# A change to a kernel

A Trainium2 kernel in raw Bass. Each change is traced through the code before it is run; then its result is given, and at the end why.

## The inputs

The reference program's inputs, by name, type and shape:

~~~text
L0_attn_x: float32 [4, 1024, 1024]
L0_attn_wq_w: float32 [1024, 1024]
L0_attn_wq_b: float32 [1024]
L0_attn_wk_w: float32 [1024, 256]
L0_attn_wk_b: float32 [256]
L0_attn_wv_w: float32 [1024, 256]
L0_attn_wv_b: float32 [256]
L0_attn_wo_w: float32 [1024, 1024]
L0_attn_wo_b: float32 [1024]
L0_ffn_router_w: float32 [4, 1024]
L0_ffn_A: float32 [4, 16, 1024]
L0_ffn_B: float32 [4, 1024, 16]
L0_c: float32 [4, 1024]
L0_wmod: float32 [1024, 6144]
~~~

## The kernel

This version passes the check below. Parts that the changes do not touch are left out, as marked.

~~~python
from contextlib import ExitStack
from dataclasses import dataclass
from typing import Any
import concourse.bass as bass
from concourse import mybir
ALU = mybir.AluOpType
ACT = mybir.ActivationFunctionType
F32 = mybir.dt.float32
F32R = mybir.dt.float32r
BF16 = mybir.dt.bfloat16
AX_X = mybir.AxisListType.X
P = 128
EPS = 1e-5
GATE_FLOOR = 0.25
def is_int(i, value):
    return isinstance(i, int) and i == value
# ... lines 17 to 26 stand in the diff
    s_ready: Any
    max_done: Any
    m_turned: Any
    m_hi_done: Any
    m_lo_done: Any
    m_in: Any
# ... lines 33 to 38 stand in the diff
    S = NTOK // NB
    KT = D // P
    NKV = w_k.shape[1]
    HD = 32
    REP = D // NKV
    G = NKV // HD
    E = 4
# ... lines 46 to 49 left out
    assert S == 2 * BLK and REP * HD == P and KT == 8 and NBLK == 8 and G == 8
    NIT = NB * G
    q_hi_d = nc.dram_tensor("q_hi_d", (NIT, P, S), F32, kind="Internal").ap()
    q_lo_d = nc.dram_tensor("q_lo_d", (NIT, P, S), F32, kind="Internal").ap()
    k_hi_d = nc.dram_tensor("k_hi_d", (NIT * HD, S), F32, kind="Internal").ap()
    k_lo_d = nc.dram_tensor("k_lo_d", (NIT * HD, S), F32, kind="Internal").ap()
    v_d = nc.dram_tensor("v_d", (NIT, P, S // P, HD), F32, kind="Internal").ap()
    att_d = nc.dram_tensor("att_d", (NIT, P, S), F32, kind="Internal").ap()
    mod_raw_d = nc.dram_tensor("mod_raw_d", (4, NB, D), F32, kind="Internal").ap()
    mod_gate_d = nc.dram_tensor("mod_gate_d", (4, NB, D), F32, kind="Internal").ap()
    with ExitStack() as whole:
        def keep(name, shape, dt):
            return whole.enter_context(nc.sbuf_tensor(name, shape, dt))
        def sem(name):
            return whole.enter_context(nc.semaphore(name))
# ... lines 65 to 80 stand in the diff
        project(nc, x, w_q, w_k, w_v, b_q, b_k, b_v, c_t, w_mod, ident_in, ident,
                q_hi_d, q_lo_d, k_hi_d, k_lo_d, v_d, mod_raw_d, mod_gate_d, ahead, q_at, k_at, m_at)
        wo_hi = keep("wo_hi", [P, KT, D], F32R)
        wo_at = nc.sbuf_base
        wo_lo = keep("wo_lo", [P, KT, D], F32R)
        assert nc.sbuf_base == wo_at + KT * D * 4
        wo_f = nc.alloc_sbuf_tensor_at("wo_f", [P, KT, D], F32, offset=wo_at)
        attend(nc, w_o, ident, wo_hi, wo_lo, wo_f, q_hi_d, q_lo_d, k_hi_d, k_lo_d, v_d, att_d, ahead, two_sum)
        finish(nc, x, b_o, lora_in, lora_out, earlier_in, ident, wo_hi, wo_lo, att_d, mod_raw_d, mod_gate_d, out,
               s_ps, q_at, k_at)
def project(nc, x, w_q, w_k, w_v, b_q, b_k, b_v, c_t, w_mod, ident_in, ident,
            q_hi_d, q_lo_d, k_hi_d, k_lo_d, v_d, mod_raw_d, mod_gate_d, ahead, q_at, k_at, m_at):
    NTOK, D = x.shape
    NB = c_t.shape[2]
    KT = D // P
    NKV = w_k.shape[1]
    KVT = NKV // P
    HD = 32
    G = NKV // HD
# ... lines 100 to 103 left out
    QG, KG, VG = KT, KVT, BLK // P
# ... lines 105 to 116 left out
    MODULATE = {-1: [("rows", 0)], 3: [("mod", 0), ("rows", 1)], 11: [("mod", 1)]}
# ... lines 118 to 171 left out
    with ExitStack() as ctx:
        def sb(name, shape, dt):
            return ctx.enter_context(nc.sbuf_tensor(name, shape, dt))
        def sem(name):
            return ctx.enter_context(nc.semaphore(name))
# ... lines 177 to 206 left out
        m_ps = ahead.s_ps[:, 1, 0:512]
# ... lines 208 to 241 left out
        with nc.Block() as block:
            @block.sync
            def _(sp):
# ... lines 245 to 250 left out
                sp.dma_start(ident[:, :], ident_in).then_inc(small_in, 16)
# ... lines 252 to 254 left out
                def load(item):
# ... lines 256 to 270 left out
                    else:
                        ch = item[1]
                        rows = slice((ch % KT) * P, (ch % KT + 1) * P)
                        if ch < KT:
                            sp.dma_start(stage[:, slot, :], w_q[rows, :]).then_inc(stage_in[slot], 16)
                        else:
                            sp.dma_start(stage[:, slot, 0:NKV], w_k[rows, :]).then_inc(stage_in[slot], 16)
                            sp.dma_start(stage[:, slot, NKV:2 * NKV], w_v[rows, :]).then_inc(stage_in[slot], 16)
# ... lines 279 to 285 left out
                def do(i, b, par, evs, vec):
                    cols = slice(par * BLK, (par + 1) * BLK)
                    for ev in evs:
                        if ev == ("fetch", 0) and is_int(i, 0):
                            pass
                        elif ev[0] == "w":
                            if ev[1] + SLOTS < W_CHUNKS:
                                load(("w", ev[1] + SLOTS))
                        elif ev[0] == "fetch":
                            fetch(i * 2 + (2 + ev[1]))
                        elif ev[0] == "group" and ev[1] < QK:
                            g = ev[1]
                            if g < QG:
                                dst_hi = q_hi_d.rearrange("i p s -> (i p) s")
                                dst_lo = q_lo_d.rearrange("i p s -> (i p) s")
                                rows = bass.ds(b * (G * P) + g * P, P)
                            else:
                                dst_hi, dst_lo = k_hi_d, k_lo_d
                                rows = bass.ds(b * (G * HD) + (g - QG) * P, P)
                            sp.wait_ge(o_hi_done, i * QK + (g + 1))
                            sp.dma_start(dst_hi[rows, cols], o_hi[:, g % 2, :].bitcast(F32)).then_inc(qk_out[g % 2], 16)
                            sp.wait_ge(o_lo_done, i * QK + (g + 1))
                            sp.dma_start(dst_lo[rows, cols], o_lo[:, g % 2, :].bitcast(F32)).then_inc(qk_out[g % 2], 16)
                        elif ev[0] == "group":
# ... lines 310 to 312 left out
                            sp.dma_start(dst, v_f[:, v % 2, :].rearrange("p (i c) -> p i c", c=HD))\
                              .then_inc(v_out[v % 2], 16)
                        elif ev[0] == "pairs":
# ... lines 316 to 318 left out
                            for row, src in ((0, k_hi_d), (1, k_hi_d), (2, k_lo_d)):
                                sp.dma_start(ahead.k_st[row * HD:(row + 1) * HD, 0, :].bitcast(F32), src[0:HD, :])\
                                  .then_inc(ahead.k_in[0], 16)
                            for pair in range(3):
                                for row, src in ((0, q_hi_d), (1, q_lo_d), (2, q_hi_d)):
                                    sp.dma_start(ahead.q_st[row * HD:(row + 1) * HD, pair, :, :].bitcast(F32),
# ... lines 325 to 335 stand in the diff
                            sp.wait_ge(stage_used, vec * (2 * SLOTS) + (MOD_CHUNKS + ev[1] * SLOTS))
                            for s in range(SLOTS):
                                sp.dma_start(stage[:, s, :],
                                             w_mod_t[:, ev[1] * SLOTS + s, bass.ds(vec * D + 2 * D, D)])\
                                  .then_inc(stage_in[s], 16)
                        elif ev == ("mod", 1):
# ... lines 342 to 351 left out
            def _(act):
                act.wait_ge(small_in, 80)
                nc.scalar.activation(ce[:, :, :], cs[:, :, :], ACT.Exp, scale=-1.0).then_inc(c_exp, 1)
# ... lines 355 to 360 left out
                def do(i, b, par, evs, vec):
                    for ev in evs:
                        if ev[0] == "stats":
                            half = i * 2 + (2 + ev[1])
                            act.wait_ge(stats_done, half + 1)
                            nc.scalar.activation(std[:, :], mv[:, :, 1], ACT.Sqrt, bias=eps[:, 0:1])\
                              .then_inc(std_done, 1)
# ... lines 368 to 375 stand in the diff
                            hf, kt = ev[1:]
                            tile = tile_at(i, hf, kt)
                            if kt == 0 and hf == 0 and not is_int(i, -1):
# ... lines 379 to 382 left out
                        elif ev[0] == "group" and ev[1] < QK:
# ... lines 384 to 390 left out
            def _(pool):
                def weights(ch):
                    slot, kt = slot_of(("w", ch)), ch % KT
                    pool.wait_ge(w_hi_done, ch + 1)
                    nc.gpsimd.tensor_tensor(w_lo[:, kt, D:NW], stage[:, slot, 0:NW - D],
                                            w_hi[:, kt, D:NW].bitcast(F32),
                                            ALU.subtract).then_inc(wkv_lo_done, 1)
                def do(i, b, par, evs, vec):
                    for ev in evs:
                        if ev[0] == "turn":
# ... lines 401 to 404 left out
                            nc.gpsimd.tensor_tensor(h_lo[1 - par][:, kt, cols], h_f[:, bank_at(i, hf, kt), :],
                                                    h_hi[1 - par][:, kt, cols].bitcast(F32), ALU.subtract)\
                              .then_inc(h_lo_done, 1)
                        elif ev[0] == "w" and ev[1] >= KT:
                            weights(ev[1])
                        elif ev[0] == "group" and ev[1] < QK:
                            g = ev[1]
                            pool.wait_ge(o_hi_done, i * QK + (g + 1))
                            nc.gpsimd.tensor_tensor(o_lo[:, g % 2, :], o_f[:, g % 2, :],
                                                    o_hi[:, g % 2, :].bitcast(F32), ALU.subtract)\
# ... lines 415 to 418 left out
            def _(dve):
# ... lines 420 to 425 left out
                nc.vector.tensor_tensor(cr[:, :, :], cs[:, :, :], ce[:, :, :], ALU.mult).then_inc(c_step, 1)
# ... lines 427 to 429 left out
                def do(i, b, par, evs, vec):
                    for ev in evs:
# ... lines 432 to 470 left out
                        elif ev[0] == "w" and ev[1] < KT:
                            ch = ev[1]
                            dve.wait_ge(w_hi_done, ch + 1)
                            nc.vector.tensor_tensor(w_lo[:, ch, 0:D], stage[:, slot_of(ev), :],
                                                    w_hi[:, ch, 0:D].bitcast(F32), ALU.subtract)\
                              .then_inc(wq_lo_done, 1)
                        elif ev[0] == "turn":
# ... lines 478 to 484 left out
                            nc.vector.tensor_scalar(h_f[:, bank, :], t_ps[:, bank, 0:HALF],
                                                    scale1[:, kt, bass.ds(at, 1)], shift[:, kt, bass.ds(at, 1)],
                                                    ALU.mult, ALU.add).then_inc(h_ready, 1)
                        elif ev[0] == "group":
# ... lines 489 to 501 left out
                        elif ev[0] == "scores":
                            e = ev[1]
                            if e == 0:
                                nc.vector.memset(ahead.k_st[3 * HD:3 * HD + 2, :, :].bitcast(F32), 1.0)
                            dve.wait_ge(ahead.s_ready, e + 1)
                            nc.vector.tensor_reduce(ahead.mx[:, e // 16, e % 16:e % 16 + 1], ahead.s_ps[:, e % 2, :],
# ... lines 508 to 516 stand in the diff
                            nc.vector.tensor_copy(mrow[:, :], m_ps[:, 0:HALF]).then_inc(row_step, 1)
                            dve.wait_ge(row_step, vec * 3 + 1)
                            nc.vector.tensor_scalar(mmax[:, :], mrow[:, :], GATE_FLOOR, None, ALU.max)
# ... lines 520 to 522 left out
                            nc.vector.scalar_tensor_tensor(mmax[:, :], mrow[:, :], 0.0, mmax[:, :], ALU.is_ge, ALU.mult)
                            nc.vector.scalar_tensor_tensor(mmin[:, :], mrow[:, :], 0.0, mmin[:, :], ALU.is_lt, ALU.mult)\
# ... lines 525 to 530 left out
            def _(pe):
                pe.wait_ge(c_done, 1)
                def modulate(c, kt):
# ... lines 534 to 536 left out
                    for j in range(4):
                        last = nc.tensor.matmul((m_ps, m1_ps)[c][32 * j:32 * j + 32, 0:HALF], c_rep[:, kt, :],
# ... lines 539 to 541 left out
                def first_groups(kt):
                    pe.wait_ge(h_lo_done, 2 * kt + 2)
                    pe.wait_ge(wq_lo_done, kt + 1)
                    for g in range(OBANKS):
                        for n, (h, w) in enumerate(((h_hi, w_hi), (h_hi, w_lo), (h_lo, w_hi))):
# ... lines 547 to 550 left out
                def do(i, b, par, evs, vec):
                    for ev in evs:
                        if ev[0] == "turn":
# ... lines 554 to 559 left out
                            for t in range(HT):
                                last = nc.tensor.transpose(t_ps[:, bank_at(i, hf, kt), t * P:(t + 1) * P],
                                                           normed(i, hf)[:, t, kt * P:(kt + 1) * P], ident[:, :])
                            last.then_inc(turned, 1)
                        elif ev == ("modulate", 0):
                            for kt in range(KT):
                                modulate(0, kt)
                        elif ev[0] == "modulate":
                            modulate(1, ev[2])
                        elif ev[0] == "shift":
                            c = ev[1]
                            pe.wait_ge(mod_step, 3 * c + 1)
                            for part in range(2):
                                last = nc.tensor.transpose((m_ps, m1_ps)[c][:, (2 + part) * P:(3 + part) * P],
                                                           o_f[:, 0, (2 * c + part) * P:(2 * c + part + 1) * P],
                                                           ident[:, :])
                            last.then_inc(mod_step, 1)
                        elif ev[0] == "first":
                            first_groups(ev[1])
                        elif ev[0] == "scores":
                            e = ev[1]
                            pair, jj, t = e // 16, e // KT % 2, e % KT
                            if e == 0:
                                pe.wait_ge(row_ready, NB)
                                pe.wait_ge(ahead.k_in[0], 48)
                            if e % 16 == 0:
# ... lines 586 to 603 stand in the diff
                            g = ev[1]
                            if g == 0:
                                pe.wait_ge(h_lo_done, i * (2 * KT) + 2 * KT)
# ... lines 607 to 610 left out
                            for kt in range(KT):
                                for n, (h, w) in enumerate(((h_hi, w_hi), (h_hi, w_lo), (h_lo, w_hi))):
# ... lines 613 to 622 left out
                        elif ev[0] == "mod":
                            part = ev[1]
                            if part == 0 and not (is_int(vec, 0)):
                                pe.wait_ge(row_ready, vec)
                            for s in range(SLOTS):
                                pe.wait_ge(stage_in[s], vec * 32 + (stage_base[s] + 16 * (part + 1)))
                                for j in range(4):
                                    last = nc.tensor.matmul(m_ps[32 * j:32 * j + 32, 0:HALF],
                                                            c_rep[:, part * SLOTS + s, :],
                                                            stage[:, s, j * HALF:(j + 1) * HALF],
                                                            start=(part == 0 and s == 0),
                                                            stop=(part == 1 and s == SLOTS - 1))
# ... lines 635 to 638 left out
def attend(nc, w_o, ident, wo_hi, wo_lo, wo_f, q_hi_d, q_lo_d, k_hi_d, k_lo_d, v_d, att_d, ahead, two_sum):
    NIT, _, S = q_hi_d.shape
    HD = 32
    REP = P // HD
    KT = w_o.shape[0] // P
    D = w_o.shape[1]
    SCALE = float(HD) ** -0.5
    QW = 512
    NQW = S // QW
    HEADS = REP // NQW
    NPAIR = NIT * REP // HEADS
    NKT = S // P
    STEPS = NKT
    TILES = STEPS * REP
    STACK = 3 * HD
    ROWS = STACK + 2
    QR = 4
    NS = HEADS * NKT
    ADDED = (0, 1, 2, 5, 6, 7)
    SUMS = len(ADDED) - 1
    LATE = (6, 7)
    TWO = 3
    TWO_STEPS = (5, 6, 7)
# ... lines 662 to 668 stand in the diff
    START_STEPS = [3, 3, 2, 2, 2, 2, 2, 2]
    assert sum(START_STEPS) == len(START_PLAN)
    STEADY_PLAN = [(1, e) for e in range(NS // 2, NS)] + [(2, e) for e in range(NS // 2)]
    def below(i, value):
        return isinstance(i, int) and i < value
    def beside(pair, slot, s):
        if is_int(pair, 0):
            at = sum(START_STEPS[:s])
            part = START_PLAN[at:at + START_STEPS[s]]
        else:
            part = STEADY_PLAN[2 * s:2 * s + 2]
        return [(pair + by, (slot + by) % QR, e) for by, e in part
                if not isinstance(pair, int) or pair + by < NPAIR]
    with ExitStack() as ctx:
        def sb(name, shape, dt):
            return ctx.enter_context(nc.sbuf_tensor(name, shape, dt))
        def ps(name, shape):
# ... lines 686 to 692 stand in the diff
        ones = sb("ones", [P, HD], F32)
        num_sb = sb("num_sb", [P, 2, QW], F32)
        den_t = sb("den_t", [P, QW // 32, 32], F32)
        rden_c = sb("rden_c", [P, QW // 32], F32)
        rden = sb("rden", [P, QW], F32)
        a_sb = sb("a_sb", [P, 2, QW], F32)
# ... lines 699 to 705 stand in the diff
        wo_in = [sem(f"wo_in{k}") for k in range(2)]
        wo_hi_done = sem("wo_hi_done")
        consts = sem("consts")
# ... lines 709 to 718 left out
        den_taken = sem("den_taken")
# ... lines 720 to 722 left out
        def pairs(eng, do):
            for pair in range(QR):
                do(pair, pair, pair // 2)
            with eng.Fori(1, NPAIR // QR - 1) as n:
                for slot in range(QR):
                    do(n * QR + slot, slot, n * 2 + slot // 2)
            for pair in range(NPAIR - QR, NPAIR):
                do(pair, pair % QR, pair // 2)
        with nc.Block() as block:
            @block.sync
            def _(sp):
                def load_q(pair, slot):
                    for row, src in ((0, q_hi_d), (1, q_lo_d), (2, q_hi_d)):
                        sp.dma_start(q_st[row * HD:(row + 1) * HD, slot, :, :].bitcast(F32),
                                     src.rearrange("i (j d) s -> (i j) d s", d=HD)[bass.ds(pair * HEADS, HEADS)]
                                     .rearrange("j d s -> d j s")).then_inc(q_in[slot], 16)
                def load_k(it, u):
                    for row, src in ((0, k_hi_d), (1, k_hi_d), (2, k_lo_d)):
                        sp.dma_start(k_st[row * HD:(row + 1) * HD, u, :].bitcast(F32), src[bass.ds(it * HD, HD), :])\
                          .then_inc(k_in[u], 16)
                def load_v(it, u):
# ... lines 744 to 754 stand in the diff
                        sp.dma_start(att_d.rearrange("i p s -> (i p) s")[bass.ds(pair * (HEADS * HD), HEADS * HD),
                                                                         h * QW:(h + 1) * QW],
                                     a_sb[h * HEADS * HD:(h + 1) * HEADS * HD, par, :]).then_inc(a_out[par], 16)
# ... lines 758 to 761 left out
                def do(pair, slot, it):
                    u = slot // 2
                    if is_int(pair, 1):
                        for part in range(2):
                            ks = slice(part * KT // 2, (part + 1) * KT // 2)
                            sp.dma_start(wo_f[:, ks, :], w_o.rearrange("(k p) n -> p k n", p=P)[:, ks])\
                              .then_inc(wo_in[part], 16)
                    if not below(pair, 1):
# ... lines 770 to 772 left out
                    if below(pair, NPAIR - QR + 1) or not isinstance(pair, int):
                        load_q(pair + (QR - 1), (slot + QR - 1) % QR)
                    if slot % 2 == 1 and not is_int(it, NIT - 1):
                        if not below(pair, 2):
                            sp.wait_ge(num_done, (pair - 1) * STEPS)
                        load_v(it + 1, 1 - u)
                    if not below(pair, 2):
                        store(pair - 2, slot % 2)
                    if not is_int(pair, NPAIR - 1):
                        put_max(pair + 1, (slot + 1) % QR)
                pairs(sp, do)
                store(NPAIR - 2, NPAIR % 2)
                store(NPAIR - 1, (NPAIR - 1) % 2)
                for u in range(2):
                    sp.wait_ge(a_out[u], 16 * NQW * NPAIR // 2)
            @block.gpsimd
            def _(pool):
                nc.gpsimd.memset(ones[:, :], 1.0).then_inc(consts, 1)
                def join(pair, par):
                    pool.wait_ge(sum_done, pair * SUMS + SUMS)
                    pool.wait_ge(two_done, pair * REP + REP)
# ... lines 794 to 797 left out
                def do(pair, slot, it):
                    if not below(pair, 1):
                        join(pair - 1, (slot - 1) % 2)
                    total = p_sum[:, slot % 2, :, :]
                    for n, kt in enumerate(ADDED[1:]):
                        if is_int(pair, NPAIR - 1) and kt in LATE:
                            continue
                        pool.wait_ge(exp_done, pair * TILES + (kt * REP + REP))
                        if n == 0:
                            if not below(pair, 2):
# ... lines 808 to 813 left out
                        if kt == DIVIDE_AFTER and not below(pair, 2):
                            divide(pair - 2, slot % 2)
                def divide(pair, par):
                    pool.wait_ge(rden_step, pair * 2 + 2)
                    pool.wait_ge(num_taken, pair + 1)
                    if not below(pair, 2):
                        pool.wait_ge(a_out[par], (pair - par) * (8 * NQW))
                    nc.gpsimd.tensor_tensor(a_sb[:, par, :], rden[:, :], num_sb[:, par, :], ALU.mult).then_inc(a_ready, 1)
                pairs(pool, do)
                divide(NPAIR - 2, NPAIR % 2)
                divide(NPAIR - 1, (NPAIR - 1) % 2)
            @block.scalar
            def _(act):
# ... lines 827 to 837 stand in the diff
                        act.wait_ge(a_ready, pair - 1)
                    nc.scalar.copy(num_sb[:, par, :], num_ps[:, :]).then_inc(num_taken, 1)
                def do(pair, slot, it):
                    for s in range(STEPS):
                        if not below(pair, 1):
# ... lines 843 to 845 left out
                            else:
                                act.wait_ge(two_done, (pair - 1) * REP + REP)
                        if isinstance(pair, int) and s in SPLIT_AT.get(pair, {}):
                            split(SPLIT_AT[pair][s])
                        for c in range(REP):
                            act.wait_ge(st_ready, pair * TILES + (s * REP + c + 1))
                            nc.scalar.activation(p_t[:, s, c, :], st_ps[:, c % 2, :], ACT.Exp, scale=SCALE)\
# ... lines 853 to 860 stand in the diff
            def _(dve):
                def maximum(pair, slot, e):
                    if e == 0 and not below(pair, 2):
                        dve.wait_ge(m_turned, pair - 1)
# ... lines 865 to 876 stand in the diff
                        dve.wait_ge(joined, pair * 16)
                    nc.vector.tensor_reduce(two_sum[:, c, :], p_t[:, TWO:TWO + 2, c, :].rearrange("p s q -> p q s"),
                                            AX_X, ALU.add).then_inc(two_done, 1)
                def divide(pair, piece):
                    if piece == 0:
                        dve.wait_ge(sum_used, pair + 1)
                        if is_int(pair, NPAIR - 1):
                            dve.wait_ge(two_used, 1)
                        nc.vector.transpose(den_t[:, :, :].rearrange("p c r -> p (c r)"), den_ps[:, :])\
                          .then_inc(den_taken, 1)
                    elif piece == 1:
                        dve.wait_ge(den_taken, pair + 1)
                        nc.vector.reciprocal(rden_c[:, :], den_t[:, :, 0]).then_inc(rden_step, 1)
                    else:
                        dve.wait_ge(rden_step, pair * 2 + 1)
                        if not below(pair, 1):
# ... lines 893 to 895 left out
                def split(k):
                    dve.wait_ge(wo_hi_done, k + 1)
# ... lines 898 to 909 stand in the diff
                            maximum(*item)
                        if is_int(pair, NPAIR - 1):
                            split(s)
                pairs(dve, do)
                add_two(NPAIR - 1, REP - 1)
                for pair in (NPAIR - 2, NPAIR - 1):
# ... lines 916 to 918 left out
            def _(pe):
                pe.wait_ge(consts, 1)
                def entry(pair, slot, e, n):
                    if e == 0 and n == 0:
                        pe.wait_ge(q_in[slot], (pair - slot) * (48 // QR) + 48)
                        if slot % 2 == 0:
                            pe.wait_ge(k_in[slot // 2], (pair - slot) * (48 // QR) + 48)
                    if n == 0 and not (is_int(pair, 0) and e < 2):
                        pe.wait_ge(max_done, pair * NS + (e - 1))
                    jj, t = e // NKT, e % NKT
                    part = nc.tensor.matmul(s_ps[:, e % 2, n * QW:(n + 1) * QW],
                                            q_st[0:STACK, slot, jj, t * P:(t + 1) * P],
                                            k_st[0:STACK, slot // 2, n * QW:(n + 1) * QW],
# ... lines 932 to 951 stand in the diff
                def add_num(pair, slot, s):
                    pe.wait_ge(exp_done, pair * TILES + (s * REP + REP))
                    if s == 0:
                        if slot % 2 == 0:
                            pe.wait_ge(v_in[slot // 2], (pair - slot) * (16 // QR) + 16)
                        if not below(pair, 1):
                            pe.wait_ge(num_taken, pair)
                    for c in range(REP):
                        last = nc.tensor.matmul(num_ps[c * HD:(c + 1) * HD, :], v_sb[:, slot // 2, s, :],
                                                p_t[:, s, c, :], start=s == 0, stop=s == NKT - 1)
                    last.then_inc(num_done, 1)
                def add_sum(pair, par):
                    last = is_int(pair, NPAIR - 1)
                    if last:
                        pe.wait_ge(sum_done, pair * SUMS + SUMS - len(LATE))
# ... lines 967 to 976 stand in the diff
                    done.then_inc(sum_used, 1)
                def add_two(pair):
                    pe.wait_ge(two_done, pair * REP + REP)
                    for c in range(REP):
                        nc.tensor.matmul(den_ps[c * HD:(c + 1) * HD, :], ones[:, :], two_sum[:, c, :],
                                         start=False, stop=False)
                    for kt in LATE:
                        for c in range(REP):
                            done = nc.tensor.matmul(den_ps[c * HD:(c + 1) * HD, :], ones[:, :], p_t[:, kt, c, :],
                                                    start=False, stop=kt == LATE[-1])
                    done.then_inc(two_used, 1)
                def after(pair, slot, s):
                    return (pair, slot, s + 1) if s < STEPS - 1 else (pair + 1, (slot + 1) % QR, 0)
                def do(pair, slot, it):
                    for s in range(STEPS):
                        before = (pair, slot, s - 1) if s else (pair - 1, (slot - 1) % QR, STEPS - 1)
                        if not (below(pair, 1) and s == 0):
# ... lines 994 to 1001 stand in the diff
                        coming = after(pair, slot, s)
                        last = is_int(pair, NPAIR - 1) and s == STEPS - 1
# ... lines 1004 to 1016 left out
                add_num(NPAIR - 1, QR - 1, STEPS - 1)
                add_sum(NPAIR - 1, (NPAIR - 1) % 2)
                add_two(NPAIR - 1)
def finish(nc, x, b_o, lora_in, lora_out, earlier_in, ident, wo_hi, wo_lo, att_d, mod_raw_d, mod_gate_d, out,
           s_ps, q_at, k_at):
    NTOK, D = x.shape
    KT = D // P
    NB = mod_raw_d.shape[1]
    G = att_d.shape[0] // NB
    E = 4
# ... lines 1027 to 1033 left out
    with ExitStack() as ctx:
        def sb(name, shape, dt):
            return ctx.enter_context(nc.sbuf_tensor(name, shape, dt))
        def at(name, shape, dt, offset):
            return nc.alloc_sbuf_tensor_at(name, shape, dt, offset=offset)
        def ps(name, shape):
            return ctx.enter_context(nc.psum_tensor(name, shape, F32))
        def sem(name):
            return ctx.enter_context(nc.semaphore(name))
# ... lines 1043 to 1134 left out
        with nc.Block() as block:
# ... lines 1136 to 1184 left out
            def _(pool):
                def do(slot, b, t):
                    now = tile_of(slot, b, t, 0)
                    if now:
# ... lines 1189 to 1191 left out
                        nc.gpsimd.tensor_tensor(a_lo[:, u, :, :], a_f[:, u, :, :], a_hi[:, u, :, :].bitcast(F32),
                                                ALU.subtract).then_inc(a_lo_done, 1)
# ... lines 1194 to 1200 left out
                    if isinstance(slot, int) and 2 <= slot < 2 + NB:
# ... lines 1202 to 1207 left out
                        nc.gpsimd.tensor_tensor(up_lo[0:ER, bb, :], up_f[0:ER, :], up_hi[0:ER, bb, :].bitcast(F32),
                                                ALU.subtract).then_inc(up_step, 1)
# ... lines 1210 to 1212 left out
            def _(act):
                def do(slot, b, t):
# ... lines 1215 to 1231 left out
                    if now:
# ... lines 1233 to 1235 left out
                        for kt in range(KT):
                            last = nc.scalar.activation(h_t[:, tt % 2, kt, :], t_ps[:, kt * P:(kt + 1) * P],
                                                        ACT.Identity, bias=batch(shift2, bb)[:, kt:kt + 1],
                                                        scale=batch(scale2, bb)[:, kt:kt + 1])
# ... lines 1240 to 1251 left out
            def _(dve):
# ... lines 1253 to 1259 left out
                def do(slot, b, t):
                    now = tile_of(slot, b, t, 2)
                    if now:
# ... lines 1263 to 1269 left out
                        nc.vector.tensor_tensor(xs, xs, batch(ga, bb), ALU.mult).then_inc(ln_step, 1)
# ... lines 1271 to 1298 left out
                    if mids:
# ... lines 1300 to 1311 left out
                        rows = logit.unsqueeze(2).broadcast_to([P, E, E])
# ... lines 1313 to 1316 left out
                        nc.vector.tensor_scalar(low[:, :], logit, top[:, 0:1], None, ALU.subtract).then_inc(low_ready, 1)
# ... lines 1318 to 1459 left out
~~~

## The check

Each version is built for the chip and then run in the instruction-level simulator with its race detector on. The run must end, and the outputs must be finite and agree with the reference within bounds. A version can fail by a data race, a semaphore race, a deadlock, NaN or inf, wrong values, a read of memory that it has not written, or a refusal by the build. The simulator fills memory that was never written with NaN and refuses most reads of bytes that still belong to an earlier tile.

## Change 1, to the kernel above

~~~diff
--- before.py
+++ after.py
@@ -17,10 +17,11 @@
 @dataclass
 class Ahead:
     q_st: Any
+    q_f: Any
     k_st: Any
     mx: Any
-    m_hi: Any
-    m_lo: Any
+    m_parts: Any
+    m_t: Any
     s_ps: Any
     q_in: Any
     k_in: Any
@@ -33,6 +34,10 @@
     qk_out: Any
     v_out: Any
 AHEAD = 22
+def put_row(sp, q_f, slot, m_t, landed):
+    rows = q_f[96:98, slot, :, :].rearrange("h j (t b r) -> h b (j t) r", b=4, r=32)
+    for b in range(4):
+        sp.dma_start(rows[:, b, :, :], m_t[32 * b:32 * b + 32, :]).then_inc(landed, 16)
 def adaln_block(nc, x, w_q, w_k, w_v, w_o, b_q, b_k, b_v, b_o, lora_in, lora_out, c_t, w_mod, ident_in, earlier_in, out):
     NTOK, D = x.shape
     NB = c_t.shape[2]
@@ -65,16 +70,18 @@
         ident = keep("ident", [P, P], F32)
         q_at = -(-nc.sbuf_base // 32) * 32
         q_st = keep("q_st", [3 * HD + 2, 4, 2, S], F32R)
+        q_f = nc.alloc_sbuf_tensor_at("q_f", [3 * HD + 2, 4, 2, S], F32, offset=q_at)
         k_at = q_at + 8 * S * 4
         k_st = keep("k_st", [3 * HD + 2, 2, S], F32R)
         two_sum = keep("two_sum", [P, 4, 512], F32)
         m_at = k_at + 2 * S * 4 + 4 * 512 * 4
-        m_hi = keep("m_hi", [16, P], F32R)
-        m_lo = keep("m_lo", [16, P], F32R)
-        assert nc.sbuf_base == m_at + 2 * P * 4
+        m_parts = keep("m_parts", [P, 32], F32R)
+        m_t = keep("m_t", [P, 32], F32)
         mx = keep("mx", [P, 2, 16], F32)
+        keep("c_room", [P, 160], F32)
+        assert nc.sbuf_base == m_at + 8 * 32 * 4
         s_ps = whole.enter_context(nc.psum_tensor("s_ps", [P, 2, S], F32))
-        ahead = Ahead(q_st, k_st, mx, m_hi, m_lo, s_ps, [sem(f"q_in{u}") for u in range(4)],
+        ahead = Ahead(q_st, q_f, k_st, mx, m_parts, m_t, s_ps, [sem(f"q_in{u}") for u in range(4)],
                       [sem(f"k_in{u}") for u in range(2)], sem("s_ready"), sem("max_done"), sem("m_turned"),
                       sem("m_hi_done"), sem("m_lo_done"), sem("m_in"),
                       [sem(f"qk_out{s}") for s in range(2)], [sem(f"v_out{s}") for s in range(2)])
@@ -325,11 +332,8 @@
                                                  src.rearrange("i (j d) s -> (i j) d s", d=HD)[2 * pair:2 * pair + 2]
                                                  .rearrange("j d s -> d j s")).then_inc(ahead.q_in[pair], 16)
                         elif ev[0] == "negate":
-                            sp.wait_ge(ahead.m_lo_done, 1)
-                            for n, part in enumerate((ahead.m_hi, ahead.m_lo)):
-                                sp.dma_start(ahead.q_st[3 * HD + n:3 * HD + n + 1, 0, :, :].bitcast(F32)
-                                             .rearrange("o j s -> o (j s)"), part[:, :].bitcast(F32))\
-                                  .then_inc(ahead.m_in, 16)
+                            sp.wait_ge(ahead.m_turned, 1)
+                            put_row(sp, ahead.q_f, 0, ahead.m_t, ahead.m_in)
                         elif ev[0] == "rows":
                             if ev == ("rows", 0) and is_int(vec, 0):
                                 sp.wait_ge(wkv_lo_done, KT)
@@ -368,8 +372,8 @@
                         elif ev[0] == "w":
                             weights(ev[1])
                         elif ev[0] == "negate":
-                            act.wait_ge(ahead.m_turned, 1)
-                            nc.scalar.activation(ahead.m_hi[:, :], ahead.s_ps[0:16, 0, 0:P], ACT.Copy, scale=-1.0)\
+                            act.wait_ge(ahead.max_done, 16)
+                            nc.scalar.activation(ahead.m_parts[:, 0:16], ahead.mx[:, 0, :], ACT.Copy, scale=-1.0)\
                               .then_inc(ahead.m_hi_done, 1)
                             nc.scalar.activation(std[:, 0:1], eps[:, 0:1], ACT.Exp)
                         elif ev[0] == "turn":
@@ -508,9 +512,11 @@
                                                     AX_X, ALU.max).then_inc(ahead.max_done, 1)
                         elif ev[0] == "negate":
                             dve.wait_ge(ahead.m_hi_done, 1)
-                            nc.vector.scalar_tensor_tensor(ahead.m_lo[:, :], ahead.s_ps[0:16, 0, 0:P], -1.0,
-                                                           ahead.m_hi[:, :].bitcast(F32), ALU.mult, ALU.subtract)\
-                              .then_inc(ahead.m_lo_done, 1)
+                            nc.vector.scalar_tensor_tensor(ahead.m_parts[:, 16:32], ahead.mx[:, 0, :], -1.0,
+                                                           ahead.m_parts[:, 0:16].bitcast(F32), ALU.mult,
+                                                           ALU.subtract).then_inc(ahead.m_lo_done, 1)
+                            dve.wait_ge(ahead.m_lo_done, 1)
+                            nc.vector.transpose(ahead.m_t[:, :], ahead.m_parts[:, :].bitcast(F32)).then_inc(ahead.m_turned, 1)
                         elif ev == ("mod", 1):
                             dve.wait_ge(stage_used, vec * (2 * SLOTS) + (MOD_CHUNKS + 2 * SLOTS))
                             dve.wait_ge(row_out, vec * (16 * 8))
@@ -586,18 +592,12 @@
                                 pe.wait_ge(ahead.q_in[pair], 48)
                             if e >= 2:
                                 pe.wait_ge(ahead.max_done, e - 1)
-                            if e == AHEAD - 2:
-                                pe.wait_ge(ahead.m_lo_done, 1)
                             for n in range(2):
                                 last = nc.tensor.matmul(ahead.s_ps[:, e % 2, n * BLK:(n + 1) * BLK],
                                                         ahead.q_st[0:3 * HD, pair, jj, t * P:(t + 1) * P],
                                                         ahead.k_st[0:3 * HD, 0, n * BLK:(n + 1) * BLK],
                                                         start=True, stop=True)
                             last.then_inc(ahead.s_ready, 1)
-                        elif ev[0] == "negate":
-                            pe.wait_ge(ahead.max_done, AHEAD - 3)
-                            nc.tensor.matmul(ahead.s_ps[0:16, 0, 0:P], ahead.mx[:, 0, :], ident[:, :],
-                                             start=True, stop=True).then_inc(ahead.m_turned, 1)
                         elif ev[0] == "group" and is_int(i, 0) and ev[1] < OBANKS:
                             pass
                         elif ev[0] == "group":
@@ -662,7 +662,7 @@
     SUM_STEP = 7
     DIVIDE_STEPS = (1, 2, 3)
     DIVIDE_AFTER = 2
-    TURN_STEP = 5
+    NEGATE_STEP = 4
     SPLIT_AT = {1: {2: 0, 4: 1, 6: 2}, 2: {2: 3, 4: 4, 6: 5}, 3: {2: 6, 4: 7}}
     assert KT == NKT and NS == 16 and sorted(ADDED + (TWO, TWO + 1)) == list(range(NKT))
     START_PLAN = [(1, e) for e in range(AHEAD - NS, NS)] + [(2, e) for e in range(NS // 2)]
@@ -686,7 +686,7 @@
             return ctx.enter_context(nc.psum_tensor(name, shape, F32))
         def sem(name):
             return ctx.enter_context(nc.semaphore(name))
-        q_st, k_st, mx, m_hi, m_lo, s_ps = ahead.q_st, ahead.k_st, ahead.mx, ahead.m_hi, ahead.m_lo, ahead.s_ps
+        q_st, k_st, mx, m_parts, m_t, s_ps = ahead.q_st, ahead.k_st, ahead.mx, ahead.m_parts, ahead.m_t, ahead.s_ps
         v_sb = sb("v_sb", [P, 2, NKT, HD], F32)
         p_t = sb("p_t", [P, NKT, REP, QW], F32)
         p_sum = sb("p_sum", [P, 2, REP, QW], F32)
@@ -699,7 +699,6 @@
         st_ps = ps("st_ps", [P, 2, QW])
         num_ps = ps("num_ps", [P, QW])
         den_ps = ps("den_ps", [P, QW])
-        m_ps = den_ps[0:NS, 0:P]
         q_in, k_in, s_ready, max_done = ahead.q_in, ahead.k_in, ahead.s_ready, ahead.max_done
         m_turned, m_hi_done, m_lo_done, m_in = ahead.m_turned, ahead.m_hi_done, ahead.m_lo_done, ahead.m_in
         v_in = [sem(f"v_in{u}") for u in range(2)]
@@ -744,11 +743,8 @@
                     sp.dma_start(v_sb[:, u, :, :], v_d.rearrange("i p t c -> (i p) t c")[bass.ds(it * P, P)])\
                       .then_inc(v_in[u], 16)
                 def put_max(pair, slot):
-                    sp.wait_ge(m_lo_done, pair + 1)
-                    for n, part in enumerate((m_hi, m_lo)):
-                        sp.dma_start(q_st[STACK + n:STACK + n + 1, slot, :, :].bitcast(F32)
-                                     .rearrange("o j s -> o (j s)"), part[:, :].bitcast(F32))\
-                          .then_inc(m_in, 16)
+                    sp.wait_ge(m_turned, pair + 1)
+                    put_row(sp, ahead.q_f, slot, m_t, m_in)
                 def store(pair, par):
                     sp.wait_ge(a_ready, pair + 1)
                     for h in range(NQW):
@@ -827,11 +823,10 @@
                 def split(k):
                     act.wait_ge(wo_in[k // (KT // 2)], 16)
                     nc.scalar.copy(wo_hi[:, k, :], wo_f[:, k, :]).then_inc(wo_hi_done, 1)
-                def max_hi(pair):
-                    act.wait_ge(m_turned, pair + 1)
-                    if not is_int(pair, 0):
-                        act.wait_ge(m_in, pair * 32)
-                    nc.scalar.activation(m_hi[:, :], m_ps, ACT.Copy, scale=-1.0).then_inc(m_hi_done, 1)
+                def max_hi(pair, slot):
+                    act.wait_ge(max_done, pair * NS + NS)
+                    act.wait_ge(m_turned, pair)
+                    nc.scalar.activation(m_parts[:, 0:NS], mx[:, slot % 2, :], ACT.Copy, scale=-1.0).then_inc(m_hi_done, 1)
                 def take_num(pair, par):
                     act.wait_ge(num_done, pair * STEPS + STEPS)
                     if not below(pair, 2):
@@ -853,8 +848,8 @@
                               .then_inc(exp_done, 1)
                             if c == 1 and s == 0 and not below(pair, 1):
                                 take_num(pair - 1, (slot - 1) % 2)
-                            if c == 1 and s == TURN_STEP and not is_int(pair, NPAIR - 1):
-                                max_hi(pair + 1)
+                            if c == REP - 1 and s == NEGATE_STEP and not is_int(pair, NPAIR - 1):
+                                max_hi(pair + 1, (slot + 1) % QR)
                 pairs(act, do)
                 take_num(NPAIR - 1, (NPAIR - 1) % 2)
             @block.vector
@@ -865,12 +860,15 @@
                     dve.wait_ge(s_ready, pair * NS + (e + 1))
                     nc.vector.tensor_reduce(mx[:, slot % 2, e:e + 1], s_ps[:, e % 2, :], AX_X, ALU.max)\
                       .then_inc(max_done, 1)
-                def max_lo(pair):
+                def max_lo(pair, slot):
                     dve.wait_ge(m_hi_done, pair + 1)
-                    if not is_int(pair, 0):
-                        dve.wait_ge(m_in, pair * 32)
-                    nc.vector.scalar_tensor_tensor(m_lo[:, :], m_ps, -1.0, m_hi[:, :].bitcast(F32), ALU.mult,
-                                                   ALU.subtract).then_inc(m_lo_done, 1)
+                    nc.vector.scalar_tensor_tensor(m_parts[:, NS:2 * NS], mx[:, slot % 2, :], -1.0,
+                                                   m_parts[:, 0:NS].bitcast(F32), ALU.mult, ALU.subtract)\
+                      .then_inc(m_lo_done, 1)
+                def turn_max(pair):
+                    dve.wait_ge(m_lo_done, pair + 1)
+                    dve.wait_ge(m_in, pair * 64)
+                    nc.vector.transpose(m_t[:, :], m_parts[:, :].bitcast(F32)).then_inc(m_turned, 1)
                 def add_two(pair, c):
                     dve.wait_ge(exp_done, pair * TILES + ((TWO + 1) * REP + c + 1))
                     if c == 0 and not below(pair, 1):
@@ -898,12 +896,14 @@
                     nc.vector.tensor_tensor(wo_lo[:, k, :], wo_f[:, k, :], wo_hi[:, k, :].bitcast(F32), ALU.subtract)
                 def do(pair, slot, it):
                     for s in range(STEPS):
-                        if s == TURN_STEP + 1 and not is_int(pair, NPAIR - 1):
-                            max_lo(pair + 1)
+                        if s == NEGATE_STEP + 1 and not is_int(pair, NPAIR - 1):
+                            max_lo(pair + 1, (slot + 1) % QR)
                         if s == 0 and not below(pair, 1):
                             add_two(pair - 1, REP - 1)
                         if s in TWO_STEPS:
                             add_two(pair, TWO_STEPS.index(s))
+                        if s == NEGATE_STEP + 1 and not is_int(pair, NPAIR - 1):
+                            turn_max(pair + 1)
                         if s in DIVIDE_STEPS and not below(pair, 2):
                             divide(pair - 2, DIVIDE_STEPS.index(s))
                         for item in beside(pair, slot, s):
@@ -932,20 +932,12 @@
                                             start=True, stop=True)
                     if n == NQW - 1:
                         part.then_inc(s_ready, 1)
-                def turn_max(pair, slot):
-                    pe.wait_ge(max_done, pair * NS + NS)
-                    if is_int(pair, 1):
-                        pe.wait_ge(m_lo_done, 1)
-                    elif not below(pair, 3):
-                        pe.wait_ge(den_taken, pair - 2)
-                    nc.tensor.matmul(m_ps, mx[:, slot % 2, :], ident[:, :], start=True, stop=True)\
-                      .then_inc(m_turned, 1)
                 def scores(pair, slot, s, c):
                     h, jj = c // HEADS, c % HEADS
                     if not (below(pair, 1) and s == 0 and c < 2):
                         pe.wait_ge(exp_done, pair * TILES + (s * REP + c - 1))
                     if s == 0 and c == 0:
-                        pe.wait_ge(m_in, pair * 32 + 32)
+                        pe.wait_ge(m_in, pair * 64 + 64)
                     nc.tensor.matmul(st_ps[:, c % 2, :], k_st[:, slot // 2, s * P:(s + 1) * P],
                                      q_st[:, slot, jj, h * QW:(h + 1) * QW], start=True, stop=True)\
                       .then_inc(st_ready, 1)
@@ -967,10 +959,8 @@
                         pe.wait_ge(den_taken, NPAIR - 1)
                     else:
                         pe.wait_ge(joined, pair * 16 + 16)
-                        if is_int(pair, NPAIR - 2):
-                            pe.wait_ge(den_taken, NPAIR - 2)
-                        else:
-                            pe.wait_ge(m_lo_done, pair + 3)
+                        if not below(pair, 1):
+                            pe.wait_ge(den_taken, pair)
                     for c in range(REP):
                         done = nc.tensor.matmul(den_ps[c * HD:(c + 1) * HD, :], ones[:, :], p_sum[:, par, c, :],
                                                 start=True, stop=not last)
@@ -994,8 +984,6 @@
                             add_num(*before)
                         if s == SUM_STEP and not below(pair, 1):
                             add_sum(pair - 1, (slot - 1) % 2)
-                        if s == TURN_STEP and not is_int(pair, NPAIR - 1):
-                            turn_max(pair + 1, (slot + 1) % QR)
                         scores(pair, slot, s, 2)
                         scores(pair, slot, s, 3)
                         halves = [(item, n) for item in beside(pair, slot, s) for n in range(NQW)]
~~~

### Trace

1. The diff, hunk by hunk.
   - `Ahead` gains `q_f`, `m_parts`, `m_t` and loses `m_hi`, `m_lo`.
   - New `put_row`: four DMAs from `m_t` into rows 96:98 of `q_f`, 16 each on `landed`.
   - Allocation: `q_f` over `q_st`; `m_parts`, `m_t`, `mx`, `c_room` from `m_at`; a new assert.
   - project SP: waits `m_turned` 1, then `put_row`.
   - project ACT: waits `max_done` 16, reads `mx`, writes `m_parts[:, 0:16]`.
   - project DVE: low part into `m_parts[:, 16:32]`, then a transpose into `m_t` that raises `m_turned`.
   - project PE: the `m_lo_done` wait and the max matmul go.
   - attend constants and names: `NEGATE_STEP = 4`; `m_ps` in `den_ps` goes.
   - attend SP, ACT, DVE: the same scheme per pair.
   - attend PE: `turn_max` goes, `m_in` counts by 64, `add_sum` waits `den_taken`.

2. Space and aliases. `m_parts` is 32 × 4 = 128 B, `m_t` 128, `mx` 2 × 16 × 4 = 128, `c_room` 640: total 1024 = 8 × 32 × 4, so the assert holds. The old layout took 1024 + 128, so the footprint shrinks. `q_f` has the shape and offset of `q_st`, 8 × 1024 × 4 = 32768 B, ending where `q_st` ends; `wo_f` is laid over `wo_lo` in the same way.

3. `mx` now lies inside the 1024 B that `project` receives as `m_at`. Is an early tenant still read when `mx` is first written? The tenant's allocation is left out. By size the candidate is `c_rep`, read by PE in `mod` and `modulate`. The first `mx` write is the reduce after `dve.wait_ge(ahead.s_ready, e + 1)`. That increment comes from a score matmul issued after `pe.wait_ge(row_ready, NB)`, so all `NB` modulation rows are finished, and the Trainium skill's TensorE page says matmuls complete in program order. For this tenant the order is closed.

4. Layout of the turned maxima. `e = jj * 8 + t`; score partition p is query p of tile t. `m_parts[32b + r, c]` holds the high part for c = 0..15 and the low part for c = 16..31. The Trainium skill's VectorE page says the DVE transpose works in independent 32×32 blocks, so `m_t[32b + c, r]` gets that value. Source order in `m_t[32b:32b+32]` is h·16 + e, then r. The target `"h j (t b r) -> h b (j t) r"` at fixed b is 2 × 16 × 32, with address j·1024 + t·128 + 32b + r. For e = 9, b = 2, r = 5: j = 1, t = 1, address 1024 + 128 + 69, which is query 69 of tile 1, matching partition 69. Values go to the right places.

5. Can the rearrange and DMA be formed? j has stride 1024, and t has stride 128 and count 8, so (j t) is one step of 128, count 16. The existing `"(i j) d s"` view likewise merges strided dims. Partition stays dim 0, with count 2. Sides have 1024 elements each; [2,16,32] against [32,32] differs in shape, as the removed [1,2048] against [16,128] did. Both are F32, so SP casts nothing.

6. Operand legality. ACT and DVE read and write SBUF. The `scalar_tensor_tensor` has two SBUF inputs, both starting at partition 0, so no quadrant mismatch. The transpose is F32 [128,32] from SBUF; `den_t` uses an F32 transpose too. Every column of `m_parts` is written before it is turned.

7. Project ordering. ACT waits `max_done` 16, so entries 0..15 are complete. DVE waits `m_hi_done` 1, writes the low part, waits `m_lo_done` 1 and transposes: the same-engine read is guarded. SP waits `m_turned` 1. Can DVE's negate precede its reduction 15 and hang? Event placement is left out, but the old chain needed `max_done` 19 before `m_hi_done`, so at least 19 reductions precede it. PE drops its `s_ps` use; entry 20 still waits `max_done` 19, meaning entry 18's bank is reduced. `negate` falls past the printed PE branches.

8. Attend, `max_hi(p+1)` at step 4, c = 3. It waits `max_done` (p+1)·16+16. For p = 0, `START_PLAN` runs 6..15 over steps of 3, 3, 2, 2, so entry 15 is in step 3. In steady state steps 0..3 do 8..15. PE issues those entries before step 4's last score on the printed order of loops, and DVE reduces them in steps 0..3, ahead of its step 5 wait. `m_turned` p+1 was raised one pair earlier (by `project` for p = 0). No cycle; the last pair, 63, skips the call.

9. Is `m_parts` overwritten while being turned? ACT waits `m_turned` = pair, so transposes 0..pair-1 are complete. DVE's low write follows `m_hi_done`, which inherits that. `turn_max` waits `m_lo_done` pair+1. Clean.

10. Is `m_t` overwritten while DMAs read it? `dve.wait_ge(m_in, pair * 64)`: four DMAs times 16 per row. For pair 1 it needs 64, from project; for pair 63, 4032, rows 0..62. Could a later row's early increments satisfy it? The Trainium skill's DMA page warns of exactly this for shared semaphores. The next row is issued only after `m_turned` pair+1, itself after that wait, so only one row is in flight and its full count is demanded. PE's `pair * 64 + 64` agrees.

11. `mx` reuse: `maximum(p+2, e=0)` at step 4 waits `m_turned` p+1, so pair p was negated and turned. `max_hi(p+1)` meanwhile reads the other half. SP target rows: slot reuse is four pairs back, and DVE's earlier `exp_done` waits precede `m_turned`, so those scores have finished. Entries read only rows 0:96.

12. `add_sum(pair)` runs in pair+1, step 7. Its old `m_lo_done` wait kept the sum from overwriting the max matmul's result in `den_ps` before it was read; that matmul is now gone. The new wait is `den_taken` = pair, for pairs 0..pair-1 taken. DVE takes pair-1 at pair+1, step 1. For pair 0 there is no earlier sum; for 62 the value is 62, as before; for 63 `den_taken` 63 remains. The overwrite is ordered and reachable.

13. Hang check at step 5: DVE waits `m_hi_done` p+2 from ACT step 4, then `add_two(p, 0)` needs `exp_done` of step 4, c = 0, already issued before `max_hi`. `turn_max` needs row p, landed before pair p's scores began. SP's `put_max(p+1)` follows `store(p-2)`, fed by divisions at steps 1..3. Nothing waits forward.

14. Weighing. No certain fault appears. The riskiest new access is the single `m_t` buffer rewritten each pair, closed by `dve.wait_ge(m_in, pair * 64)`; next is `mx` in the early region, closed by `row_ready` through `s_ready` as far as printed lines show. The forecast is a pass, with residual risk in left-out aliases.

Verdict before the run: it passes the check (chance of passing: 83 in 100).

### Result

The version read memory that it had not written, or went out of bounds.

~~~text
RuntimeError: Attempt to read data for sbuf tensor q_st (id: 7) accessed memory that's potentially conflicting with
  - q_f_49 (line 73, 
~~~

## Trying a fix

The message, cut after "line 73,", refuses a read of `q_st` (id 7) because its bytes conflict with `q_f_49`; line 73 is where `q_f` is allocated at `offset=q_at`. `put_row` writes rows 96:98 through `q_f`, then the score matmul reads all rows of the same slot through `q_st`. The write and the read name two tensors over the same bytes, so the read is refused, although `m_in` orders it. The added `q_f` allocation set this off. `wo_f` is no precedent: likely each of its views is read only for what was written through it. A repair must write the rows through `q_st` itself, as the old `.bitcast(F32)` copies did. Both `put_row` calls share the slip, so the helper, its calls and the field change together.

~~~diff
--- before.py
+++ after.py
@@ -18,5 +18,4 @@
 class Ahead:
     q_st: Any
-    q_f: Any
     k_st: Any
     mx: Any
@@ -35,6 +34,6 @@
     v_out: Any
 AHEAD = 22
-def put_row(sp, q_f, slot, m_t, landed):
-    rows = q_f[96:98, slot, :, :].rearrange("h j (t b r) -> h b (j t) r", b=4, r=32)
+def put_row(sp, q_st, slot, m_t, landed):
+    rows = q_st[96:98, slot, :, :].bitcast(F32).rearrange("h j (t b r) -> h b (j t) r", b=4, r=32)
     for b in range(4):
         sp.dma_start(rows[:, b, :, :], m_t[32 * b:32 * b + 32, :]).then_inc(landed, 16)
@@ -71,5 +70,4 @@
         q_at = -(-nc.sbuf_base // 32) * 32
         q_st = keep("q_st", [3 * HD + 2, 4, 2, S], F32R)
-        q_f = nc.alloc_sbuf_tensor_at("q_f", [3 * HD + 2, 4, 2, S], F32, offset=q_at)
         k_at = q_at + 8 * S * 4
         k_st = keep("k_st", [3 * HD + 2, 2, S], F32R)
@@ -82,5 +80,5 @@
         assert nc.sbuf_base == m_at + 8 * 32 * 4
         s_ps = whole.enter_context(nc.psum_tensor("s_ps", [P, 2, S], F32))
-        ahead = Ahead(q_st, q_f, k_st, mx, m_parts, m_t, s_ps, [sem(f"q_in{u}") for u in range(4)],
+        ahead = Ahead(q_st, k_st, mx, m_parts, m_t, s_ps, [sem(f"q_in{u}") for u in range(4)],
                       [sem(f"k_in{u}") for u in range(2)], sem("s_ready"), sem("max_done"), sem("m_turned"),
                       sem("m_hi_done"), sem("m_lo_done"), sem("m_in"),
@@ -334,5 +332,5 @@
                         elif ev[0] == "negate":
                             sp.wait_ge(ahead.m_turned, 1)
-                            put_row(sp, ahead.q_f, 0, ahead.m_t, ahead.m_in)
+                            put_row(sp, ahead.q_st, 0, ahead.m_t, ahead.m_in)
                         elif ev[0] == "rows":
                             if ev == ("rows", 0) and is_int(vec, 0):
@@ -745,5 +743,5 @@
                 def put_max(pair, slot):
                     sp.wait_ge(m_turned, pair + 1)
-                    put_row(sp, ahead.q_f, slot, m_t, m_in)
+                    put_row(sp, q_st, slot, m_t, m_in)
                 def store(pair, par):
                     sp.wait_ge(a_ready, pair + 1)
~~~

With `q_f` gone, the four copies and the score matmul name the same tensor, so the conflict has no second owner. Space and the count of 64 per row stay unchanged. The new risk is the rearrange on a bitcast slice, but the older copies already bitcast a slice and then rearranged it. A fault hidden behind the refused read, in `m_t`, `mx` or the early tenant, remains possible; a pass is likely. Chance of passing: 84 in 100.

The patched version passed the check.

The run confirms that one name for the bytes lifts the refusal and that no second fault showed; the patched version was not run on a chip. It does not itself show which read was refused; the score matmuls of `project` and of `entry` read only rows 0:96 of `q_st`, which `put_row` does not write. Copies, addresses and waits are as before, so the patch only quiets the check, giving up no part of the scheme.

## Why change 1 failed

The rule comes from the stated check: bytes that belong to one tensor are refused to most reads through another. Before the change, `put_max` wrote its rows through a bitcast view of the tensor that the matmuls read.

On a chip the fault is likely harmless (not run): both names reach the same addresses with 4-byte elements, and `pe.wait_ge(m_in, pair * 64 + 64)` orders the row before its read. The Trainium skill's DMA page says the full semaphore count means the data landed. So the repair satisfies the checker's ownership rule.

The trace in hindsight. Step 2 went wrong. It checked the shape and offset of `q_f`, then closed with "`wo_f` is laid over `wo_lo` in the same way". The use of that pair was not compared. `split` reads `wo_f[:, k, :]` and only then writes `wo_lo[:, k, :]` under its own name, so a later read of `wo_lo[:, k, :]` finds bytes that `wo_lo` wrote last. The check's own sentence about a read of bytes that still belong to an earlier tile pointed at the danger.

Step 11 noted that entries read only rows 0:96 and that earlier scores had finished, but did not ask through which name `scores` reads all 98 rows. Step 14 then ranked ordering risks first and never listed the alias. The pair numbers 62 and 63 in steps 8, 10 and 12 and the count 4032 rest on a batch count of 4, which the assert on `NBLK` likely gives, though the definition of `NBLK` is left out; the formulas are right. The ordering arguments in steps 7 to 13 fit the patched version's pass under the race detector, which keeps the same waits.

To carry over. Where a change adds a second tensor over live bytes with `alloc_sbuf_tensor_at`, list for each read the name that last wrote those bytes; equal addresses and correct semaphores alone do not satisfy this simulator.
